# A change to a kernel

A Trainium2 kernel in raw Bass. Each change is traced through the code before it is run; then its result is given, and at the end why.

## The kernel

This version passes the check below. Parts that the changes do not touch are left out, as marked.

~~~python
import math
from contextlib import ExitStack
import concourse.bass as bass
from concourse import mybir
F32 = mybir.dt.float32
F16 = mybir.dt.float16
I32 = mybir.dt.int32
ALU = mybir.AluOpType
ACT = mybir.ActivationFunctionType
AX = mybir.AxisListType.X
P = 128
EPS = 1e-5
# ... lines 13 to 18 left out
HALF = 1536.0
# ... lines 20 to 25 left out
        self.sem, self.per = sem, per
    def count(self, row, n):
        return row * self.per + n
def build(nc, x, ctx_in, mask, g_x, g_f, Wq, bq, Wk, bk, Wv, bv, Wo, bo, ln_g, ln_b, res_scale,
          gate_w, gate_b, val_w, val_b, out_w, out_b, out):
    B, S, D = x.shape
    T = ctx_in.shape[1]
    F = gate_w.shape[0]
    NH = 16
    HD = D // NH
    KC = D // P
    FC = F // P
    NT = S // P
    CW = 512
    NCH = F // CW
    HPC = P // HD
    NPAIR = NH // 2
# ... lines 43 to 45 left out
    es = ExitStack()
    with es:
        es.enter_context(nc.allow_non_contiguous_dma(reason="small tables"))
        def sb(name, shape, dt=F32):
            return es.enter_context(nc.sbuf_tensor(name, shape, dt))
        def sem(name):
            return es.enter_context(nc.semaphore(name))
        def per_row(name, per):
            return Signal(sem(name), per)
# ... lines 55 to 70 left out
        def room(n, k=1):
            return arena[:, n * KC * D:(n + k) * KC * D]
        gs = room(0, 2).rearrange("p (t f) -> p t f", t=2)
        vs = room(2, 2).rearrange("p (t f) -> p t f", t=2)
        probs = room(4, 2).rearrange("p (j s) -> p j s", j=NPAIR)
        qT = room(6).rearrange("p (k s) -> p k s", k=KC)
# ... lines 77 to 79 left out
        cT_hi, cT_lo = high_low(7)
        hT_hi, hT_lo = high_low(8)
        resid = room(9).rearrange("p (t d) -> p t d", t=NT)
# ... lines 83 to 89 stand in the diff
        wq_hi, wq_lo, wo_hi, wo_lo = (sb(n, [P, KC, D], F16) for n in ("wq_hi", "wq_lo", "wo_hi", "wo_lo"))
        gate_bias = sb("gate_bias", [P, F])
        val_bias = sb("val_bias", [P, F])
        bo_b = sb("bo_b", [P, D])
        gamma_b = sb("gamma_b", [P, D])
# ... lines 95 to 102 stand in the diff
        xqT = sb("xqT", [P, 2, KC, P], F16)
        hidT = sb("hidT", [P, FC, P], F16)
        eye = sb("eye", [P, P])
        eye16 = sb("eye16", [P, P], F16)
        ones = sb("ones", [P, P])
        bq_c = sb("bq_c", [P, KC])
# ... lines 109 to 117 left out
        down_q = sb("down_q", [P, 1])
# ... lines 119 to 127 left out
        round_c = sb("round_c", [P, 2])
        minus_half = sb("minus_half", [P, 1])
        stats = sb("stats", [P, NT, 3, 6])
        mv = sb("mv", [P, NT, 3, 2])
        var_e = sb("var_e", [P, 3, NT])
        rstd = sb("rstd", [P, 3, NT])
# ... lines 134 to 140 left out
        hmax = sb("hmax", [P, NT, 2])
        hg = sb("hg", [P, NT])
# ... lines 143 to 152 stand in the diff
            return ap.bitcast(F16).rearrange("p (n two) -> p n two", two=2)[:, :, 0]
        s_tab = sem("tables_loaded")
# ... lines 155 to 157 left out
        s_zero = sem("blocks_zeroed")
# ... lines 159 to 173 left out
        s_met_sp, s_met_dve, s_met_pool = (sem(f"{e}_waits_met") for e in ("sync", "vector", "pool"))
# ... lines 175 to 179 left out
        mask_set = per_row("mask_set", 1)
        st1 = per_row("ln1_stats", NT)
        ag1 = per_row("ln1_mean_var", NT)
        ve1 = per_row("ln1_var_eps", NT)
        rs1 = per_row("ln1_rstd", NT)
        sh1 = per_row("ln1_shift", NT)
        h_ready = per_row("ln1_out", NT)
        h_tr = per_row("h_transposed", NT)
        hi_ready = per_row("hT_high_ready", NT)
        lo_ready = per_row("hT_low_ready", NT)
        q_done = per_row("q_product", KC)
        qT_ready = per_row("qT_ready", KC)
# ... lines 192 to 202 stand in the diff
        ln_ag = per_row("ln23_mean_var", 2 * NT)
# ... lines 204 to 207 left out
        x1_ready = per_row("x1_ready", NT)
# ... lines 209 to 213 left out
        xq_ready = per_row("x_rounded", NT)
        res_ready = per_row("resid_ready", NT)
        xq_tr = per_row("xq_transposed", NT)
        xqT_ready = per_row("xqT_ready", NT)
        g_done = per_row("gate_product", NT * NCH)
        v_done = per_row("val_product", NT * NCH)
        g_out = per_row("gate_copied", NT * NCH)
        v_out = per_row("val_copied", NT * NCH)
        silu_done = per_row("silu_done", NT * 2)
        hid_ready = per_row("hidden_ready", NT * 2)
        hm_ready = per_row("hidden_max", NT * 2)
        hg_ready = per_row("hidden_gamma", NT)
        hr_ready = per_row("hidden_gamma_inverse", NT)
        hs_ready = per_row("hidden_scales", NT)
        hq_ready = per_row("hidden_rounded", NT * 2)
        hid_tr = per_row("hidden_transposed", NT * 2)
        hidT_ready = per_row("hidT_ready", NT * 2)
        o_done = per_row("out_product", NT)
        y_ready = per_row("y_ready", NT)
        y_stored = [per_row(f"y_stored{t}", 16) for t in range(NT)]
        def wait(eng, signal, row, n):
            value = signal.count(row, n)
            if isinstance(value, int) and value <= 0:
                return
            eng.wait_ge(signal.sem, value)
        def wait_alone(eng, met, signal, row, n):
# ... lines 240 to 254 stand in the diff
            def bcast(ap, n):
                return ap.rearrange("(a n) -> a n", a=1).to_broadcast([P, n])
            sp.dma_start(blocks(ctx_raw), ctx_in.rearrange("b t d -> (b t) d")
# ... lines 258 to 277 left out
            sp.wait_ge(s_kv, 2)
            sp.dma_start(kT_dram.rearrange("p m b t -> p (m b t)"), kT_all).then_inc(s_kvd, 16)
            sp.dma_start(v_dram.rearrange("(r p) n -> p r n", p=P), blocks(v_all)).then_inc(s_kvd, 16)
            sp.wait_ge(s_wtr, W_GROUPS)
# ... lines 282 to 302 stand in the diff
                    if t >= 2 and att:
                        residual_x(a, t - 2)
                    if t == 0 and att:
                        wait_alone(sp, s_met_sp, sc_done, a - 1, NPAIR)
# ... lines 307 to 321 stand in the diff
            rows(sp, body)
            for t in range(NT):
                wait(sp, y_stored[t], B - 1, 16)
        @block.gpsimd
        def _(pool):
# ... lines 327 to 329 left out
            G.affine_select(out=eye[:], in_=eye[:], compare_op=ALU.not_equal, fill=1.0, base=0,
                            pattern=[[-1, P]], channel_multiplier=1).then_inc(s_eye, 1)
            pool.wait_ge(s_eye, 2)
            G.tensor_copy(eye16[:], eye[:]).then_inc(s_eye, 1)
# ... lines 334 to 339 stand in the diff
                                       bass.bass_isa.ReduceOp.max).then_inc(s_amax, 1)
            pool.wait_ge(s_const, 1)
            def update(row, t):
                wait(pool, xt_loaded[t % 2], row, 16 * (t // 2 + 1))
                G.tensor_tensor(xres[:, t % 2, :], xres[:, t % 2, :], beta_b[:], ALU.add).then_inc(xres_ready.sem, 1)
                for k in range(2):
# ... lines 346 to 370 stand in the diff
                    if ffn:
                        for h in range(2):
                            wait(pool, silu_done, b, 2 * t + h + 1)
                            wait(pool, v_out, b, NCH * t + 2 * h + 2)
# ... lines 375 to 391 stand in the diff
            A = nc.scalar
            act.wait_ge(s_tab, 16 * N_TABLES)
            A.activation(tanh_x[:], gates[:, 0:1], ACT.Tanh)
            A.activation(tanh_f[:], gates[:, 1:2], ACT.Tanh).then_inc(s_tanh, 1)
            for n, raw in enumerate((gate_raw, val_raw, out_raw)):
                act.wait_ge(s_wrec, n + 1)
                for c in range(W_CHUNKS):
# ... lines 399 to 423 stand in the diff
                    A.activation(xa[:, t % 2, :], xa[:, t % 2, :], ACT.Identity, scale=rstd[:, 0, t:t + 1],
                                 bias=shift1[:, t:t + 1]).then_inc(h_ready.sem, 1)
# ... lines 426 to 490 stand in the diff
            V = nc.vector
            step = [0]
            def then(ins):
                step[0] += 1
                ins.then_inc(s_step, 1)
# ... lines 496 to 506 stand in the diff
                then(V.tensor_scalar(one, src, -FMAX, -LIM, ALU.is_lt, ALU.mult))
                V.tensor_tensor(y, y, one, ALU.add)
                then(V.tensor_scalar(fin, src, 0.0, 0.0, ALU.mult, ALU.is_equal))
                then(V.copy_predicated(y, fin, src))
# ... lines 511 to 562 left out
            for n, raw in enumerate((gate_raw, val_raw, out_raw)):
# ... lines 564 to 573 left out
                for c in range(W_CHUNKS):
                    dve.wait_ge(s_wround, W_CHUNKS * n + c + 1)
                    cols = raw[:, c * F:(c + 1) * F]
                    V.tensor_scalar(cols, cols, ROUND + 1.0, ROUND - 1.0, ALU.min, ALU.max).then_inc(s_wclip, 1)
                if n == 0:
                    dve.wait_ge(s_kvd, 32)
                for g in range(W_GROUPS):
                    dve.wait_ge(s_wtr, W_GROUPS * n + g + 1)
# ... lines 582 to 618 stand in the diff
                    n = 2 * t + k + 1
                    V.bn_stats(stats[:, t, 1 + k, :], src).then_inc(ln_stat.sem, 1)
# ... lines 621 to 625 left out
                def delta_stats(row, t):
                    wait(dve, wo_done, row, t + 1)
                    V.scalar_tensor_tensor(out=delta[:], in0=psA[0][:], scalar=rs_down[:, 0:1], in1=bo_b[:],
                                           op0=ALU.mult, op1=ALU.add).then_inc(d_ready.sem, 1)
                    wait(dve, d_ready, row, t + 1)
                    mean_var(row, t, 0, delta[:])
                def new_x(row, t):
                    V.scalar_tensor_tensor(out=delta[:], in0=delta[:], scalar=mv[:, t, 1, 0:1], in1=gamma_b[:],
                                           op0=ALU.subtract, op1=ALU.mult).then_inc(sd_ready.sem, 1)
# ... lines 635 to 647 stand in the diff
                                    apply_absolute_value=True).then_inc(xm_ready.sem, 1)
# ... lines 649 to 659 left out
                def x_stats(t):
                    wait(dve, xa_loaded[t % 2], c, 16 * (t // 2 + 1))
                    V.bn_stats(stats[:, t, 0, :], xa[:, t % 2, :]).then_inc(st1.sem, 1)
                    wait_alone(dve, s_met_dve, st1, c, t + 1)
                    V.bn_aggr(mv[:, t, 0, :], stats[:, t, 0, :]).then_inc(ag1.sem, 1)
                    wait(dve, ag1, c, t + 1)
                    V.tensor_scalar(var_e[:, 0, t:t + 1], mv[:, t, 0, 1:2], EPS, None, ALU.add).then_inc(ve1.sem, 1)
                def x_shift(t):
                    wait(dve, rs1, c, t + 1)
                    V.scalar_tensor_tensor(out=shift1[:, t:t + 1], in0=mv[:, t, 0, 0:1], scalar=-1.0,
                                           in1=rstd[:, 0, t:t + 1], op0=ALU.mult, op1=ALU.mult).then_inc(sh1.sem, 1)
# ... lines 671 to 719 stand in the diff
            M = nc.tensor
# ... lines 721 to 751 left out
            for n, raw in enumerate((gate_raw, val_raw, out_raw)):
# ... lines 753 to 756 left out
                for g in range(W_GROUPS):
# ... lines 758 to 762 left out
                    for i in range(8):
                        if n < 2:
                            k, r = g // 2, 8 * (g % 2) + i
                            src = codes[:, r * D + k * P:r * D + (k + 1) * P]
                        else:
                            k, r = 2 * g + i // KC, i % KC
                            src = codes[:, r * F + k * P:r * F + (k + 1) * P]
# ... lines 770 to 776 stand in the diff
                    if i == 0:
                        wait(pe, xqT_ready, b, t + 1)
                    for ps, w, done, used in ((psG[i % 2], wg, g_done, g_out), (psV[i % 2], wv, v_done, v_out)):
                        if n > 2:
                            wait(pe, used, b, n - 2)
                        for k in range(KC):
# ... lines 783 to 811 stand in the diff
                    for n, (lhsT, rhs) in enumerate(pairs):
                        ins = M.matmul(ps[:], lhsT, rhs, start=(n == 0), stop=(n == len(pairs) - 1))
                    return ins
                def query(m):
                    if m == 0:
                        wait(pe, lo_ready, a, NT)
                    if m == 1:
                        wait(pe, d_ready, b, 2)
                    if m >= 2:
                        wait(pe, qT_ready, a, m - 1)
                    cols = slice(m * P, (m + 1) * P)
                    products(psA[(m + 1) % 2], [(w[:, k, cols], h[:, k, :]) for k in range(KC)
                                                for w, h in ((wq_hi, hT_hi), (wq_hi, hT_lo), (wq_lo, hT_hi))]
                             ).then_inc(q_done.sem, 1)
                def scores(j):
                    m, r = j // 2, (j % 2) * 2 * HD
                    if j == 0:
                        wait(pe, qT_ready, a, KC)
                        wait(pe, kv_loaded, a, 16 * 6)
                        if pre:
                            wait(pe, lo_ready, c, 1)
                    if j == 1:
                        wait(pe, d_ready, b, 3)
                    if j >= 2:
# ... lines 836 to 862 stand in the diff
                             ).then_inc(wo_done.sem, 1)
                def h_transpose(t):
                    wait(pe, h_ready, c, t + 1)
# ... lines 866 to 938 stand in the diff
W_GROUPS = 8
# ... lines 940 to 943 left out
def kernel(**inputs):
# ... lines 945 to 948 left out
    arrays, args = {}, []
    for name in _INS:
        a = np.atleast_1d(np.ascontiguousarray(inputs[name]))
        arrays[f"in_{name}"] = a
        args.append(nc.dram_tensor(f"in_{name}", a.shape, mybir.dt.from_np(a.dtype), kind="ExternalInput").ap())
# ... lines 954 to 957 left out
~~~

## The check

Each version is built for the chip and then run in the instruction-level simulator with its race detector on. The run must end, and the outputs must be finite and agree with the reference within bounds. A version can fail by a data race, a semaphore race, a deadlock, NaN or inf, wrong values, a read of memory that it has not written, or a refusal by the build. The simulator fills memory that was never written with NaN and refuses most reads of bytes that still belong to an earlier tile.

## Change 1, to the kernel above

~~~diff
--- before.py
+++ after.py
@@ -83,7 +83,7 @@
         xa = room(10)[:, 0:2 * D].rearrange("p (t d) -> p t d", t=2)
         xres = room(10)[:, 2 * D:].rearrange("p (t d) -> p t d", t=2)
         xq32 = room(11)[:, 0:2 * D].rearrange("p (t d) -> p t d", t=2)
-        den = room(11)[:, 2 * D:].rearrange("p (t d) -> p t d", t=2)
+        c_tok = room(11)[:, 2 * D:].rearrange("p (t d) -> p t d", t=2)
         gate_raw, val_raw, out_raw = room(0, 4), room(4, 4), room(0, 4)
         wq_raw, wo_raw = room(8), room(9)
         nan_a, nan_b = area(3), area(4)
@@ -95,8 +95,8 @@
         beta_b = sb("beta_b", [P, D])
         outb_b = sb("outb_b", [P, D])
         kcur = sb("kcur", [P, KC, 2 * T])
-        vcur = sb("vcur", [P, NPAIR, 2 * HD])
-        den_ones = sb("den_ones", [P, 2 * HD])
+        vcur = sb("vcur", [P, NPAIR, 2 * HD + 2])
+        den_inv = sb("den_inv", [P, NT, NH])
         delta = sb("delta", [P, D])
         x1 = sb("x1", [P, D])
         x1c = sb("x1c", [P, D])
@@ -143,10 +143,11 @@
         hr = sb("hr", [P, NT])
         hscale = sb("hscale", [P, NT])
         oscale = sb("oscale", [P, NT])
-        bank = [es.enter_context(nc.psum_tensor(f"bank{i}", [P, CW], F32)) for i in range(8)]
+        psum = es.enter_context(nc.psum_tensor("psum", [P, 8 * CW], F32))
+        bank = [psum[:, i * CW:(i + 1) * CW] for i in range(8)]
         psG, psV, psA = bank[0:2], bank[2:4], bank[4:6]
         psT, psO = bank[6], bank[7]
-        psPV = [(psA[0], psA[1]), (psV[0], psV[1])]
+        psPV = psum[:, 4 * CW:6 * CW].rearrange("p (j n) -> p j n", j=NPAIR)
         def half(b):
             return b[:, :].bitcast(F16)
         def low(ap):
@@ -192,11 +193,12 @@
         sc_done = per_row("scores_product", NPAIR)
         p_ready = per_row("exp_ready", NPAIR)
         p_clip = per_row("exp_bounded", NPAIR // 2)
-        pv_done = per_row("pv_product", KC)
-        den_ready = per_row("denominators_inverse", KC)
-        c_ready = per_row("attention_output", KC)
-        ch_ready = per_row("cT_high_ready", KC)
-        cl_ready = per_row("cT_low_ready", KC)
+        pv_done = per_row("pv_product", NT)
+        den_ready = per_row("denominators_inverse", NT)
+        c_ready = per_row("attention_output", NT)
+        c_tr = per_row("attention_output_transposed", NT)
+        ch_ready = per_row("cT_high_ready", NT)
+        cl_ready = per_row("cT_low_ready", NT)
         wo_done = per_row("wo_product", NT)
         d_ready = per_row("delta_ready", NT)
         ln_stat = per_row("ln23_stats", 2 * NT)
@@ -240,15 +242,17 @@
             wait(eng, signal, row, n)
             eng.sem_inc(met, 1)
         block = es.enter_context(nc.Block())
-        def before(row, t):
-            return (row, t) if t else (row - 1, NT)
+        def ahead(row, t, n):
+            return row + (t + n) // NT, (t + n) % NT
         def rows(eng, body):
-            body(-2, False, False, True)
-            body(-1, False, True, True)
-            with eng.Fori(0, B - 2) as b:
-                body(b, True, True, True)
-            body(B - 2, True, True, False)
-            body(B - 1, True, False, False)
+            body(-2, False, False, False, True)
+            body(-1, False, False, True, True)
+            body(0, False, True, True, True)
+            with eng.Fori(1, B - 2) as b:
+                body(b, True, True, True, True)
+            body(B - 2, True, True, True, False)
+            body(B - 1, True, True, False, False)
+            body(B, True, False, False, False)
         SETUP_BANKS = 6
         @block.sync
         def _(sp):
@@ -282,21 +286,17 @@
             sp.dma_start(out_raw.rearrange("p (r n) -> p r n", n=F),
                          out_w.rearrange("(r p) n -> p r n", p=P)).then_inc(s_wt[2], 16)
             sp.wait_ge(s_kvd, 32)
-            sp.wait_ge(s_zero, 1)
+            sp.wait_ge(s_zero, 3)
             def residual_x(row, t):
-                if t >= 2:
-                    wait_alone(sp, s_met_sp, x1_ready, row, t - 1)
-                else:
-                    wait_alone(sp, s_met_sp, x1_ready, row - 1, NT + t - 1)
+                last, u = ahead(row, t, -2)
+                wait_alone(sp, s_met_sp, x1_ready, last, u + 1)
                 sp.dma_start(xres[:, t % 2, :], x[row, t * P:(t + 1) * P, :]).then_inc(xt_loaded[t % 2].sem, 16)
-            def body(b, ffn, att, pre):
+            def body(b, prev, ffn, att, pre):
                 a, c = b + 1, b + 2
                 for t in range(NT):
                     if pre:
-                        if t >= 2:
-                            wait_alone(sp, s_met_sp, h_tr, c, t - 1)
-                        else:
-                            wait_alone(sp, s_met_sp, h_tr, c - 1, NT + t - 1)
+                        last, u = ahead(c, t, -2)
+                        wait_alone(sp, s_met_sp, h_tr, last, u + 1)
                         sp.dma_start(xa[:, t % 2, :], x[c, t * P:(t + 1) * P, :]).then_inc(xa_loaded[t % 2].sem, 16)
                     if t < 2 and ffn:
                         residual_x(b, t + 2)
@@ -307,15 +307,13 @@
                         for i in range(HPC):
                             sp.dma_start(kcur[HD * i:HD * (i + 1), :, (i % 2) * T:(i % 2 + 1) * T],
                                          kT_dram[HD * i:HD * (i + 1), :, a, :]).then_inc(kv_loaded.sem, 16)
-                        wait_alone(sp, s_met_sp, pv_done, a - 1, KC)
+                        wait_alone(sp, s_met_sp, pv_done, a - 1, NT)
                         for e in range(2):
                             src = v_dram.rearrange("(b t) (j e d) -> b t j e d", t=T, e=2, d=HD)
                             sp.dma_start(vcur[e * T:(e + 1) * T, :, e * HD:(e + 1) * HD],
                                          src[a, :, :, e, :]).then_inc(kv_loaded.sem, 16)
-                    if ffn and t:
-                        store(b, t - 1)
-                if ffn:
-                    store(b, NT - 1)
+                    if (t < 2 and prev) or (t >= 2 and ffn):
+                        store(*ahead(b, t, -2))
             def store(b, t):
                 wait_alone(sp, s_met_sp, y_ready, b, t + 1)
                 sp.dma_start(out[b, t * P:(t + 1) * P, :], resid[:, t, :]).then_inc(y_stored[t].sem, 16)
@@ -334,6 +332,10 @@
             G.memset(kcur[:], 0.0)
             G.memset(minus_half[:], -0.5)
             G.memset(vcur[:], 0.0).then_inc(s_zero, 1)
+            pool.wait_ge(s_zero, 1)
+            for e in range(2):
+                G.memset(vcur[e * T:(e + 1) * T, :, 2 * HD + e:2 * HD + e + 1], 1.0).then_inc(s_zero, 1)
+            pool.wait_ge(s_zero, 3)
             for n in range(3):
                 pool.wait_ge(s_amax1, n + 1)
                 G.partition_all_reduce(amax[:, n:n + 1], amax1[:, n:n + 1], P,
@@ -346,25 +348,23 @@
                     wait(pool, ln_ve, row, 2 * t + k + 1)
                     G.tensor_tensor(rstd[:, 1 + k, t:t + 1], var_e[:, 1 + k, t:t + 1], minus_half[:],
                                     ALU.pow).then_inc(ln_rs.sem, 1)
-                if t >= 2:
-                    wait_alone(pool, s_met_pool, xq_tr, row, t - 1)
-                else:
-                    wait_alone(pool, s_met_pool, xq_tr, row - 1, NT + t - 1)
+                last, u = ahead(row, t, -2)
+                wait_alone(pool, s_met_pool, xq_tr, last, u + 1)
                 wait_alone(pool, s_met_pool, xs_ready, row, t + 1)
                 G.tensor_scalar(xq32[:, t % 2, :], x1c[:], xscale[:, t:t + 1], ROUND, ALU.mult,
                                 ALU.add).then_inc(xq_ready.sem, 1)
                 wait(pool, y_stored[t], row - 1, 16)
                 G.tensor_tensor(resid[:, t, :], x1[:], outb_b[:], ALU.add).then_inc(res_ready.sem, 1)
-            def body(b, ffn, att, pre):
+            def body(b, prev, ffn, att, pre):
                 a, c = b + 1, b + 2
                 if att:
                     wait(pool, p_ready, a - 1, NPAIR)
                     G.tensor_copy(scur[:, 0:1], att_scale[:, bass.ds(a, 1)])
                     G.tensor_copy(scur[:, 1:2], att_bias[:, bass.ds(a, 1)]).then_inc(mask_set.sem, 1)
                 for t in range(NT):
-                    if ffn and t < NT - 1:
-                        update(b, t + 1)
-                    if pre and t < NT - 1:
+                    if (ffn and t < NT - 1) or (att and t == NT - 1):
+                        update(*ahead(b, t, 1))
+                    if pre:
                         wait(pool, ve1, c, t + 1)
                         G.tensor_tensor(rstd[:, 0, t:t + 1], var_e[:, 0, t:t + 1], minus_half[:],
                                         ALU.pow).then_inc(rs1.sem, 1)
@@ -375,17 +375,6 @@
                             cols = slice(h * F // 2, (h + 1) * F // 2)
                             G.tensor_tensor(vs[:, t % 2, cols], gs[:, t % 2, cols], vs[:, t % 2, cols],
                                             ALU.mult).then_inc(hid_ready.sem, 1)
-                    if att and t == NT - 1:
-                        for g in range(KC):
-                            wait(pool, ch_ready, a, g + 1)
-                            G.tensor_tensor(cT_lo[:, g, :], den[:, g % 2, :], cT_hi[:, g, :],
-                                            ALU.subtract).then_inc(cl_ready.sem, 1)
-                    if pre and t == NT - 1:
-                        wait(pool, ve1, c, t + 1)
-                        G.tensor_tensor(rstd[:, 0, t:t + 1], var_e[:, 0, t:t + 1], minus_half[:],
-                                        ALU.pow).then_inc(rs1.sem, 1)
-                    if att and t == NT - 1:
-                        update(a, 0)
             rows(pool, body)
         @block.scalar
         def _(act):
@@ -399,25 +388,23 @@
                     cols = raw[:, c * F:(c + 1) * F]
                     A.activation(cols, cols, ACT.Identity, scale=wrec[:, n:n + 1],
                                  bias=round_c[:, 0:1]).then_inc(s_wround, 1)
-            def body(b, ffn, att, pre):
+            def body(b, prev, ffn, att, pre):
                 a, c = b + 1, b + 2
-                def silu(t):
-                    for h in range(2):
-                        cols = slice(h * F // 2, (h + 1) * F // 2)
-                        wait(act, g_out, b, NCH * t + 2 * h + 2)
-                        A.activation(gs[:, t % 2, cols], gs[:, t % 2, cols],
-                                     ACT.Silu).then_inc(silu_done.sem, 1)
-                def quant(t):
-                    wait(act, hs_ready, b, t + 1)
+                def silu(t, h):
+                    cols = slice(h * F // 2, (h + 1) * F // 2)
+                    wait(act, g_out, b, NCH * t + 2 * h + 2)
+                    A.activation(gs[:, t % 2, cols], gs[:, t % 2, cols], ACT.Silu).then_inc(silu_done.sem, 1)
+                def quant(row, t):
+                    wait(act, hs_ready, row, t + 1)
                     for h in range(2):
                         cols = slice(h * F // 2, (h + 1) * F // 2)
                         A.activation(gs[:, t % 2, cols], vs[:, t % 2, cols], ACT.Identity,
                                      scale=hscale[:, t:t + 1], bias=round_c[:, 0:1]).then_inc(hq_ready.sem, 1)
-                def hidden_T(t):
-                    for h, src in enumerate((psT, psG[0])):
-                        wait(act, hid_tr, b, 2 * t + h + 1)
+                def hidden_T(row, t):
+                    for h in range(2):
+                        wait(act, hid_tr, row, 2 * t + h + 1)
                         A.activation(hidT[:, h * FC // 2:(h + 1) * FC // 2, :].rearrange("p k n -> p (k n)"),
-                                     half(src), ACT.Identity,
+                                     half(psO), ACT.Identity,
                                      bias=round_c[:, 1:2]).then_inc(hidT_ready.sem, 1)
                 def norm(t):
                     wait(act, sh1, c, t + 1)
@@ -426,65 +413,50 @@
                 def h_high(t):
                     wait(act, h_tr, c, t + 1)
                     A.copy(hT_hi[:, :, t * P:(t + 1) * P],
-                           psA[1][:, :].rearrange("p (k n) -> p k n", k=KC)).then_inc(hi_ready.sem, 1)
+                           psA[1].rearrange("p (k n) -> p k n", k=KC)).then_inc(hi_ready.sem, 1)
                 def exps(js):
                     for j in js:
                         wait(act, sc_done, a, j + 1)
                         A.activation(probs[:, j, :], psA[(j + 1) % 2][:], ACT.Exp, scale=scur[:, 0:1],
                                      bias=scur[:, 1:2]).then_inc(p_ready.sem, 1)
-                def c_high(g):
-                    wait(act, c_ready, a, g + 1)
-                    if g == 0:
+                def c_high(t):
+                    wait(act, c_tr, a, t + 1)
+                    if t == 0:
                         wait(act, wo_done, b, NT)
-                    A.copy(cT_hi[:, g, :], den[:, g % 2, :]).then_inc(ch_ready.sem, 1)
-                if att:
-                    for m in range(KC):
-                        wait(act, q_done, a, m + 1)
-                        A.activation(qT[:, m, :], psA[(m + 1) % 2][:], ACT.Identity, scale=down_q[:, 0:1],
-                                     bias=bq_c[:, m:m + 1]).then_inc(qT_ready.sem, 1)
-                if ffn:
-                    silu(0)
-                if pre:
-                    norm(0)
-                    h_high(0)
-                if att:
-                    wait(act, mask_set, a, 1)
-                    exps(range(0, NPAIR // 2))
-                if ffn:
-                    quant(0)
-                if att:
-                    exps(range(NPAIR // 2, NPAIR))
-                if ffn:
-                    silu(1)
-                if pre:
-                    norm(1)
-                if ffn:
-                    hidden_T(0)
-                if pre:
-                    h_high(1)
-                if ffn:
-                    quant(1)
-                    silu(2)
-                if pre:
-                    norm(2)
-                if ffn:
-                    hidden_T(1)
-                if pre:
-                    h_high(2)
-                if ffn:
-                    quant(2)
-                    silu(3)
-                if att:
-                    for g in range(KC):
-                        c_high(g)
-                if ffn:
-                    hidden_T(2)
-                if pre:
-                    norm(3)
-                    h_high(3)
-                if ffn:
-                    quant(3)
-                    hidden_T(3)
+                    A.copy(cT_hi[:, :, t * P:(t + 1) * P],
+                           psT.rearrange("p (k n) -> p k n", k=KC)).then_inc(ch_ready.sem, 1)
+                for t in range(NT):
+                    if att and t == 0:
+                        for m in range(KC):
+                            wait(act, q_done, a, m + 1)
+                            A.activation(qT[:, m, :], psA[(m + 1) % 2][:], ACT.Identity, scale=down_q[:, 0:1],
+                                         bias=bq_c[:, m:m + 1]).then_inc(qT_ready.sem, 1)
+                    last = ahead(b, t, -1)
+                    down = prev if t == 0 else ffn
+                    if att and t == 1:
+                        wait(act, mask_set, a, 1)
+                        exps(range(0, NPAIR // 2))
+                    if down:
+                        quant(*last)
+                    if att and t == 1:
+                        exps(range(NPAIR // 2, NPAIR))
+                    if att and t == 2:
+                        c_high(0)
+                    if ffn:
+                        silu(t, 0)
+                    if att and t == 2:
+                        c_high(1)
+                    if down:
+                        hidden_T(*last)
+                    if att and t == 2:
+                        c_high(2)
+                    if ffn:
+                        silu(t, 1)
+                    if att and t == 2:
+                        c_high(3)
+                    if pre:
+                        norm(t)
+                        h_high(t)
             rows(act, body)
         @block.vector
         def _(dve):
@@ -496,11 +468,7 @@
                 dve.wait_ge(s_step, step[0])
             V.memset(ones[:], 1.0)
             V.memset(round_c[:, 0:1], ROUND)
-            V.memset(round_c[:, 1:2], -HALF)
-            V.memset(den_ones[0:T, HD:2 * HD], 0.0)
-            V.memset(den_ones[T:P, 0:HD], 0.0)
-            V.memset(den_ones[0:T, 0:HD], 1.0)
-            then(V.memset(den_ones[T:P, HD:2 * HD], 1.0))
+            then(V.memset(round_c[:, 1:2], -HALF))
             def clean(y, src, one, two):
                 fin = two.bitcast(I32)
                 V.tensor_scalar(y, src, FMAX, LIM, ALU.is_gt, ALU.mult)
@@ -582,37 +550,40 @@
                     src = half(bank[g % SETUP_BANKS])
                     V.tensor_scalar(ternary[:, (n * W_GROUPS + g) * 1024:(n * W_GROUPS + g + 1) * 1024], src,
                                     -HALF, None, ALU.add).then_inc(s_wcopy, 1)
-            def body(b, ffn, att, pre):
+            def body(b, prev, ffn, att, pre):
                 a, c = b + 1, b + 2
                 def gate_val(t, n):
                     cols = slice(n * CW, (n + 1) * CW)
                     count = NCH * t + n + 1
+                    if n == 0:
+                        last, u = ahead(b, t, -2)
+                        wait(dve, hid_tr, last, 2 * u + 2)
                     wait(dve, g_done, b, count)
                     V.scalar_tensor_tensor(out=gs[:, t % 2, cols], in0=psG[n % 2][:], scalar=dgs[:, t:t + 1],
                                            in1=gate_bias[:, cols], op0=ALU.mult, op1=ALU.add).then_inc(g_out.sem, 1)
                     wait(dve, v_done, b, count)
                     V.scalar_tensor_tensor(out=vs[:, t % 2, cols], in0=psV[n % 2][:], scalar=dvs[:, t:t + 1],
                                            in1=val_bias[:, cols], op0=ALU.mult, op1=ALU.add).then_inc(v_out.sem, 1)
-                def hidden_scale(t):
+                def hidden_scale(row, t):
                     for h in range(2):
-                        wait(dve, hid_ready, b, 2 * t + h + 1)
+                        wait(dve, hid_ready, row, 2 * t + h + 1)
                         V.tensor_reduce(hmax[:, t, h:h + 1], vs[:, t % 2, h * F // 2:(h + 1) * F // 2], AX, ALU.max,
                                         apply_absolute_value=True).then_inc(hm_ready.sem, 1)
-                    wait(dve, hm_ready, b, 2 * t + 2)
+                    wait(dve, hm_ready, row, 2 * t + 2)
                     V.tensor_scalar(hg[:, t:t + 1], hmax[:, t, 0:1], hmax[:, t, 1:2], QEPS, ALU.max,
                                     ALU.max).then_inc(hg_ready.sem, 1)
-                    wait(dve, hg_ready, b, t + 1)
+                    wait(dve, hg_ready, row, t + 1)
                     V.reciprocal(hr[:, t:t + 1], hg[:, t:t + 1]).then_inc(hr_ready.sem, 1)
                     V.tensor_scalar(oscale[:, t:t + 1], hg[:, t:t + 1], deq[:, 2:3], None, ALU.mult)
-                    wait(dve, hr_ready, b, t + 1)
+                    wait(dve, hr_ready, row, t + 1)
                     V.tensor_scalar(hscale[:, t:t + 1], hr[:, t:t + 1], QMAX, None, ALU.mult).then_inc(hs_ready.sem, 1)
-                def result(t):
-                    wait(dve, o_done, b, t + 1)
-                    wait(dve, res_ready, b, t + 1)
+                def result(row, t):
+                    wait(dve, o_done, row, t + 1)
+                    wait(dve, res_ready, row, t + 1)
                     V.scalar_tensor_tensor(out=resid[:, t, :], in0=psO[:], scalar=oscale[:, t:t + 1],
                                            in1=resid[:, t, :], op0=ALU.mult, op1=ALU.add).then_inc(y_ready.sem, 1)
-                def xq_T(t):
-                    wait(dve, xq_tr, b, t + 1)
+                def xq_T(row, t):
+                    wait(dve, xq_tr, row, t + 1)
                     V.tensor_scalar(xqT[:, t % 2, :, :].rearrange("p k n -> p (k n)"), half(psT)[:, 0:D], -HALF, None,
                                     ALU.add).then_inc(xqT_ready.sem, 1)
                 def mean_var(row, t, k, src):
@@ -635,13 +606,15 @@
                     wait(dve, sd_ready, row, t + 1)
                     wait(dve, ln_rs, row, 2 * t + 1)
                     wait(dve, xres_ready, row, t + 1)
-                    wait(dve, res_ready, *before(row, t))
+                    last, u = ahead(row, t, -1)
+                    wait(dve, res_ready, last, u + 1)
                     V.scalar_tensor_tensor(out=x1[:], in0=delta[:], scalar=rstd[:, 1, t:t + 1], in1=xres[:, t % 2, :],
                                            op0=ALU.mult, op1=ALU.add).then_inc(x1_ready.sem, 1)
                     wait(dve, x1_ready, row, t + 1)
                     mean_var(row, t, 1, x1[:])
                 def input_scale(row, t):
-                    wait(dve, xq_ready, *before(row, t))
+                    last, u = ahead(row, t, -1)
+                    wait(dve, xq_ready, last, u + 1)
                     V.tensor_scalar(x1c[:], x1[:], mv[:, t, 2, 0:1], None, ALU.subtract).then_inc(xc_ready.sem, 1)
                     wait(dve, xc_ready, row, t + 1)
                     V.tensor_reduce(xmax[:, t:t + 1], x1c[:], AX, ALU.max,
@@ -671,49 +644,79 @@
                 def h_low(t):
                     wait(dve, hi_ready, c, t + 1)
                     V.tensor_tensor(hT_lo[:, :, t * P:(t + 1) * P],
-                                    psA[1][:, :].rearrange("p (k n) -> p k n", k=KC),
+                                    psA[1].rearrange("p (k n) -> p k n", k=KC),
                                     hT_hi[:, :, t * P:(t + 1) * P], ALU.subtract).then_inc(lo_ready.sem, 1)
                 def bound(i):
                     wait(dve, p_ready, a, 2 * i + 2)
                     both = probs[:, 2 * i:2 * i + 2, :]
                     V.tensor_scalar(both, both, EXP_HI, EXP_LO, ALU.min, ALU.max).then_inc(p_clip.sem, 1)
-                def attention_out(g):
-                    wait(dve, pv_done, a, g + 1)
-                    if g >= 2:
-                        wait(dve, cl_ready, a, g - 1)
-                    else:
-                        wait(dve, cl_ready, a - 1, KC + g - 1)
-                    V.reciprocal(den[:, g % 2, :], psPV[g % 2][1][:]).then_inc(den_ready.sem, 1)
-                    wait(dve, den_ready, a, g + 1)
-                    V.tensor_tensor(den[:, g % 2, :], psPV[g % 2][0][:], den[:, g % 2, :],
-                                    ALU.mult).then_inc(c_ready.sem, 1)
-                def slot(t, steps):
-                    for n in range(NCH):
-                        if ffn:
-                            gate_val(t, n)
-                        for on, do, *args in steps.get(n, ()):
-                            if on:
-                                do(*args)
-                if ffn:
-                    xq_T(0)
-                    delta_stats(b, 1)
-                slot(0, {0: [(ffn, new_x, b, 1)], 1: [(ffn, input_scale, b, 1)], 2: [(pre, x_stats, 0)],
-                         3: [(pre, x_shift, 0), (ffn, xq_T, 1), (pre, h_low, 0)]})
-                if ffn:
-                    delta_stats(b, 2)
-                slot(1, {0: [(ffn, new_x, b, 2)], 1: [(ffn, hidden_scale, 0)],
-                         2: [(ffn, input_scale, b, 2), (att, bound, 0)],
-                         3: [(pre, x_stats, 1), (att, bound, 1), (pre, x_shift, 1), (ffn, xq_T, 2),
-                             (att, bound, 2), (att, bound, 3), (ffn, result, 0), (pre, h_low, 1)]})
-                if ffn:
-                    delta_stats(b, 3)
-                slot(2, {0: [(ffn, new_x, b, 3)], 1: [(ffn, hidden_scale, 1)], 2: [(ffn, input_scale, b, 3)],
-                         3: [(pre, x_stats, 2), (ffn, xq_T, 3), (pre, x_shift, 2), (ffn, result, 1), (pre, h_low, 2)]})
-                slot(3, {1: [(ffn, hidden_scale, 2)],
-                         3: [(att, attention_out, g) for g in range(KC)] + [
-                             (pre, x_stats, 3), (ffn, result, 2), (pre, x_shift, 3), (att, delta_stats, a, 0),
-                             (ffn, hidden_scale, 3), (att, new_x, a, 0), (pre, h_low, 3), (att, input_scale, a, 0),
-                             (ffn, result, 3)]})
+                def attention_out(t):
+                    wait(dve, pv_done, a, t + 1)
+                    V.reciprocal(den_inv[:, t, :].rearrange("p (j e) -> p j e", e=2),
+                                 psPV[:, :, 2 * HD:2 * HD + 2]).then_inc(den_ready.sem, 1)
+                    last, u = ahead(a, t, -2)
+                    wait(dve, c_tr, last, u + 1)
+                    wait(dve, den_ready, a, t + 1)
+                    V.tensor_tensor(c_tok[:, t % 2, :].rearrange("p (j e d) -> p j e d", e=2, d=HD),
+                                    psPV[:, :, 0:2 * HD].rearrange("p j (e d) -> p j e d", e=2),
+                                    den_inv[:, t, :].rearrange("p (j e a) -> p j e a", e=2, a=1)
+                                    .to_broadcast([P, NPAIR, 2, HD]), ALU.mult).then_inc(c_ready.sem, 1)
+                def c_low(t):
+                    wait(dve, ch_ready, a, t + 1)
+                    cols = slice(t * P, (t + 1) * P)
+                    V.tensor_tensor(cT_lo[:, :, cols], psT.rearrange("p (k n) -> p k n", k=KC), cT_hi[:, :, cols],
+                                    ALU.subtract).then_inc(cl_ready.sem, 1)
+                for t in range(NT):
+                    nxt, last, older = (ahead(b, t, n) for n in (1, -1, -2))
+                    update = att if t == NT - 1 else ffn
+                    scale = prev if t == 0 else ffn
+                    done = prev if t < 2 else ffn
+                    out_now = att and t == 2
+                    if update:
+                        delta_stats(*nxt)
+                    if ffn:
+                        gate_val(t, 0)
+                    if out_now:
+                        attention_out(0)
+                    if done:
+                        result(*older)
+                    if update:
+                        new_x(*nxt)
+                    if scale:
+                        hidden_scale(*last)
+                    if ffn:
+                        gate_val(t, 1)
+                    if out_now:
+                        c_low(0)
+                        attention_out(1)
+                    if update:
+                        input_scale(*nxt)
+                    if ffn:
+                        gate_val(t, 2)
+                    if out_now:
+                        c_low(1)
+                        attention_out(2)
+                    if att and t == 1:
+                        bound(0)
+                        bound(1)
+                    if pre:
+                        x_stats(t)
+                    if ffn:
+                        gate_val(t, 3)
+                    if out_now:
+                        c_low(2)
+                        attention_out(3)
+                    if pre:
+                        x_shift(t)
+                    if att and t == 1:
+                        bound(2)
+                        bound(3)
+                    if out_now:
+                        c_low(3)
+                    if update:
+                        xq_T(*nxt)
+                    if pre:
+                        h_low(t)
             rows(dve, body)
         @block.tensor
         def _(pe):
@@ -770,7 +773,7 @@
                         ins = M.transpose(half(bank[g % SETUP_BANKS])[:, i * P:(i + 1) * P], src, eye16[:])
                     ins.then_inc(s_wtr, 1)
             pe.wait_ge(s_wcopy, 3 * W_GROUPS)
-            def body(b, ffn, att, pre):
+            def body(b, prev, ffn, att, pre):
                 a, c = b + 1, b + 2
                 def gate_val(t, i):
                     n = NCH * t + i + 1
@@ -783,29 +786,27 @@
                             ins = M.matmul(ps[:], xqT[:, t % 2, k, :], w[:, k, i * CW:(i + 1) * CW],
                                            start=(k == 0), stop=(k == KC - 1))
                         ins.then_inc(done.sem, 1)
-                def xq_transpose(t):
-                    wait(pe, xq_ready, b, t + 1)
+                def xq_transpose(row, t):
+                    wait(pe, xq_ready, row, t + 1)
                     codes = low(xq32[:, t % 2, :])
                     for k in range(KC):
                         ins = M.transpose(half(psT)[:, k * P:(k + 1) * P], codes[:, k * P:(k + 1) * P], eye16[:])
                     ins.then_inc(xq_tr.sem, 1)
-                def down(t):
+                def hidden_transpose(row, t, h):
                     codes = low(gs[:, t % 2, :])
-                    for h, ps in enumerate((psT, psG[0])):
-                        wait(pe, hq_ready, b, 2 * t + h + 1)
-                        if h == 0:
-                            wait(pe, xqT_ready, b, min(t + 3, NT))
-                        if h == 1:
-                            wait(pe, g_out, b, NCH * min(t + 1, NT - 1) + 3)
-                        for i in range(FC // 2):
-                            k = h * FC // 2 + i
-                            ins = M.transpose(half(ps)[:, i * P:(i + 1) * P], codes[:, k * P:(k + 1) * P], eye16[:])
-                        ins.then_inc(hid_tr.sem, 1)
-                    if t:
-                        wait(pe, y_ready, b, t)
+                    wait(pe, hq_ready, row, 2 * t + h + 1)
+                    if h == 0:
+                        last, u = ahead(row, t, -1)
+                        wait(pe, y_ready, last, u + 1)
+                    else:
+                        wait(pe, hidT_ready, row, 2 * t + 1)
+                    for i in range(FC // 2):
+                        k = h * FC // 2 + i
+                        ins = M.transpose(half(psO)[:, i * P:(i + 1) * P], codes[:, k * P:(k + 1) * P], eye16[:])
+                    ins.then_inc(hid_tr.sem, 1)
+                def down(row, t):
+                    wait(pe, hidT_ready, row, 2 * t + 2)
                     for k in range(FC):
-                        if k % (FC // 2) == 0:
-                            wait(pe, hidT_ready, b, 2 * t + k // (FC // 2) + 1)
                         ins = M.matmul(psO[:], hidT[:, k, :], wo2[:, k, :], start=(k == 0), stop=(k == FC - 1))
                     ins.then_inc(o_done.sem, 1)
                 def products(ps, pairs):
@@ -836,27 +837,30 @@
                         wait(pe, p_ready, a, j - 1)
                     M.matmul(psA[(j + 1) % 2][:], kcur[r:r + 2 * HD, m, :], qT[r:r + 2 * HD, m, :],
                              start=True, stop=True).then_inc(sc_done.sem, 1)
-                def weighted(g):
-                    if g == 0:
+                def weighted(t):
+                    if t == 0:
                         wait(pe, d_ready, b, NT)
                         if pre:
-                            wait(pe, lo_ready, c, 3)
+                            wait(pe, lo_ready, c, 2)
                         wait(pe, p_clip, a, NPAIR // 2)
-                    if g == 1 and ffn:
-                        wait(pe, v_out, b, NT * NCH)
-                    if g >= 2:
-                        wait(pe, c_ready, a, g - 1)
-                    values, sums = psPV[g % 2]
-                    for e in range(2):
-                        M.matmul(values[e * 2 * HD:(e + 1) * 2 * HD, :], vcur[:, 2 * g + e, :], probs[:, 2 * g + e, :],
-                                 start=True, stop=True)
-                    for e in range(2):
-                        ins = M.matmul(sums[e * 2 * HD:(e + 1) * 2 * HD, :], den_ones[:], probs[:, 2 * g + e, :],
+                    else:
+                        wait(pe, c_ready, a, t)
+                    for j in range(NPAIR):
+                        ins = M.matmul(psPV[:, j, 0:2 * HD + 2], probs[:, j, t * P:(t + 1) * P], vcur[:, j, :],
                                        start=True, stop=True)
                     ins.then_inc(pv_done.sem, 1)
+                def c_transpose(t):
+                    wait(pe, c_ready, a, t + 1)
+                    if t:
+                        wait(pe, cl_ready, a, t)
+                    else:
+                        wait(pe, xqT_ready, b, NT - 1)
+                    for k in range(KC):
+                        ins = M.transpose(psT[:, k * P:(k + 1) * P], c_tok[:, t % 2, k * P:(k + 1) * P], eye[:])
+                    ins.then_inc(c_tr.sem, 1)
                 def project(row, t):
                     if t == 0:
-                        wait(pe, cl_ready, row, KC)
+                        wait(pe, cl_ready, row, NT)
                     rows_t = slice(t * P, (t + 1) * P)
                     products(psA[0], [(o[:, k, rows_t], w[:, k, :]) for k in range(KC)
                                       for o, w in ((cT_hi, wo_hi), (cT_hi, wo_lo), (cT_lo, wo_hi))]
@@ -866,73 +870,48 @@
                     for k in range(KC):
                         ins = M.transpose(psA[1][:, k * P:(k + 1) * P], xa[:, t % 2, k * P:(k + 1) * P], eye[:])
                     ins.then_inc(h_tr.sem, 1)
-                if ffn:
-                    xq_transpose(0)
-                    project(b, 1)
-                if att:
-                    query(0)
-                    query(1)
-                for i in range(NCH):
-                    if ffn:
-                        gate_val(0, i)
-                    if att and i < 2:
-                        query(2 + i)
-                if ffn:
-                    xq_transpose(1)
-                if pre:
-                    if att:
-                        wait(pe, qT_ready, a, KC)
-                    h_transpose(0)
-                if ffn:
-                    if att:
-                        wait(pe, qT_ready, a, KC)
-                    else:
-                        wait(pe, d_ready, b, 2)
-                    project(b, 2)
-                for i in range(NCH):
-                    if ffn:
-                        gate_val(1, i)
-                    if att:
-                        scores(2 * i)
-                        scores(2 * i + 1)
-                if ffn:
-                    xq_transpose(2)
-                    down(0)
-                if pre:
-                    if att:
-                        wait(pe, p_ready, a, NPAIR)
-                    wait(pe, lo_ready, c, 1)
-                    h_transpose(1)
-                if ffn:
-                    if att:
-                        wait(pe, p_ready, a, NPAIR)
-                    else:
-                        wait(pe, d_ready, b, 3)
-                    project(b, 3)
+                for t in range(NT):
+                    nxt, last = ahead(b, t, 1), ahead(b, t, -1)
+                    update = att if t == NT - 1 else ffn
+                    finish = prev if t == 0 else ffn
+                    if update:
+                        if t == 1 and att:
+                            wait(pe, qT_ready, a, KC)
+                        if t == 2 and att:
+                            wait(pe, p_ready, a, NPAIR)
+                        if t == 3:
+                            wait(pe, c_ready, a, NT)
+                        project(*nxt)
                     for i in range(NCH):
-                        gate_val(2, i)
-                    xq_transpose(3)
-                    down(1)
-                if pre:
-                    wait(pe, lo_ready, c, 2)
-                    h_transpose(2)
-                if ffn:
-                    for i in range(NCH):
-                        gate_val(3, i)
-                if att:
-                    for g in range(KC):
-                        weighted(g)
-                if ffn:
-                    down(2)
-                if att:
-                    project(a, 0)
-                if pre:
-                    if att:
-                        wait(pe, c_ready, a, 3)
-                    wait(pe, lo_ready, c, 3)
-                    h_transpose(3)
-                if ffn:
-                    down(3)
+                        if ffn:
+                            gate_val(t, i)
+                        if att and t == 0:
+                            query(i)
+                        if att and t == 1:
+                            scores(2 * i)
+                            scores(2 * i + 1)
+                        if att and t == 2:
+                            weighted(i)
+                            if i:
+                                c_transpose(i - 1)
+                        if finish and i >= 2:
+                            hidden_transpose(*last, i - 2)
+                    if att and t == 2:
+                        c_transpose(NT - 1)
+                    if pre:
+                        if att and t == 0:
+                            wait(pe, qT_ready, a, KC)
+                        if att and t == 1:
+                            wait(pe, p_ready, a, NPAIR)
+                        if att and t == 2:
+                            wait(pe, c_ready, a, NT)
+                        h_transpose(t)
+                    if update:
+                        if att and t == 2:
+                            wait(pe, cl_ready, a, NT)
+                        xq_transpose(*nxt)
+                    if finish:
+                        down(*last)
             rows(pe, body)
 N_TABLES = 14
 W_CHUNKS = 4
~~~

### Trace

1. The hunks, in order.
- `den` in room(11) becomes `c_tok`, same bytes.
- `vcur` grows to 66 columns per pair, `den_ones` (256 B) goes, and `den_inv` (4*16*4 = 256 B) arrives; net +64 B.
- Eight PSUM tensors become one `psum` of 8 banks. `psPV` is banks 4 and 5 seen as [P, 8, 128].
- Signals: `pv_done`, `den_ready`, `c_ready`, `ch_ready`, `cl_ready` are per NT, and `c_tr` is new.
- `ahead` and a fourth flag `prev`; `rows` gains a peeled body(0) and a body(B).
- Sync: `s_zero` 3, stores two tiles late.
- Pool: ones columns, `update(*ahead(b, t, 1))`, and the cT_lo work removed.
- ACT: quant and hidden_T one tile late, c_high per token tile.
- DVE: new slot order, attention_out, c_low.
- PE: hidden transposes into `psO` inside the gate loop, `weighted`, `c_transpose`, a new slot order.

2. Shapes. `wk`-style indexing gives D=512, KC=NT=NCH=4, F=2048, NH=16, HD=32, NPAIR=8, T=64. `M.matmul(psPV[:, j, 0:2 * HD + 2], probs[:, j, t * P:(t + 1) * P], vcur[:, j, :]` has K=128, M=128, N=66, output starting at column 128*j. Four pairs share a bank and none crosses one. Each has `start=True`, which clears the bank's bits and not its data (the Trainium skill's PSUM page), and nothing accumulates afterwards. Legal.

3. Are the ones columns right and ordered? Rows e*64.. hold head e's keys, and column 64+e is 1 there and 0 elsewhere, so column 64+e sums head e. Pool waits `s_zero` 1 before the two memsets, and sync waits for 3 before it loads vcur. PE waits `kv_loaded`, which follows. Closed.

4. DVE operands. The reciprocal reads [P, 8, 2] over two banks; the Trainium skill's advanced page says one instruction may read several PSUM banks. The multiply has free dims (8, 2, 32), one PSUM input and an SBUF broadcast. Three free dims fit. c_tok order (j e d) is head 2j+e. c_transpose of fp32 with `eye` fills psT as [dim, k, token], matching `cT_hi[:, :, t * P:(t + 1) * P]`.

5. psA reuse. h_transpose(t) lost its `lo_ready` wait. Is h_low(t-1) finished? h_transpose waits `h_ready` from norm(t), which waits `sh1` from x_shift(t), which follows h_low(t-1) on the strict FIFO VectorE queue. Scores(0) waits `lo_ready` 1, weighted(0) waits `lo_ready` 2 and `d_ready` NT, and weighted(t) waits `c_ready` t. h_transpose(2) waits `c_ready` NT. Closed.

6. psT and psO. c_transpose(0) waits `xqT_ready` 3, the copy of tile 2. Later ones wait `cl_ready`, and xq_transpose(b,3) waits `cl_ready` NT. hidden_transpose h=0 waits `y_ready` of the tile before, h=1 waits the first `hidT_ready`, and down waits the second. Closed. gate_val n=1 has no `used` wait, but `xqT_ready(b,1)` comes from xq_T(b,0), after DVE's last gate_val of the earlier row. Closed.

7. Body(-2) and body(-1): finish and down are False everywhere, so PE needs no `hq_ready`. In body(-1), queries run with `lo_ready(0,4)`, and q_done and qT_ready alternate. `project(0, 0)` at t=3 needs `cl_ready(0,4)`, which the c_high/c_low chain supplies. These end.

8. Body(0), prev False. At t=0 finish is False, so queries 0..3 pass freely and ACT's four q copies complete.
At t=1 PE runs, for i=2, scores(4), scores(5), hidden_transpose((0,0),0). The last waits `hq_ready` value 1. ACT runs exps(0..3), then quant(0,0), then exps(4..7). Scores 0..3 are already issued, so quant is reached: the split of the exps serves this. hs_ready needs hidden_scale(0,0) on DVE after delta_stats(0,2), gate 0 and new_x, all available.

9. Body(0), t=2. Could c_high and hidden_T lock?
- ACT order: quant(0,1), c_high(0), silu(2,0), c_high(1), hidden_T(0,1), c_high(2), silu(2,1), c_high(3).
- PE order: weighted(0); weighted(1), c_transpose(0); weighted(2), c_transpose(1), hidden h=0; weighted(3), c_transpose(2), hidden h=1; c_transpose(3).
- c_high(1) needs c_transpose(1), which is before hidden h=0. c_transpose(2) needs c_low(1), which needs c_high(1). hidden_T is then fed by both transposes, and c_high(2) follows.

`y_ready(0,1)` comes from result(0,0) after attention_out(0). It runs.

10. Body(0), t=3: last=(0,2), so quant(0,2) brings `hq_ready` to 6 (tiles 0, 1, 2 at two each). Tile (0,3) is left for body(1), t=0, where last=(0,3).

11. Body(1) (first loop trip), prev, ffn and att True, t=0. The same question as in step 8, for queries.
- PE, i=2: gate_val(0,2), `query(i)` = query(2), then `if finish and i >= 2: hidden_transpose(*last, i - 2)` = hidden_transpose((0,3), 0). It executes `wait(pe, hq_ready, row, 2 * t + h + 1)`: row 0, value 7. query(3) comes only at i=3, behind this wait on the same queue.
- ACT, t=0: the first block is `for m in range(KC): wait(act, q_done, a, m + 1)` with a=2. For m=3 the value is 2*4+4 = 12. Only after that loop comes `if down: quant(*last)`, the sole place where quant(0,3) is issued.
- `q_done` after query(2) is 11, since query(3) has not issued. `hq_ready` is 6.

PE waits for 7, which needs quant(0,3); ACT waits for 12, which needs query(3). Neither engine passes a wait out of order.

12. Could another increment free it? `hq_ready.sem` is incremented only in quant and `q_done.sem` only in query; both are positive values, so `wait` does not skip them. The DVE supply of hs_ready(0,3) does not matter, because ACT stands ahead of quant. query(2) itself passes: it needs qT_ready(2,1), given after query(0). So the cycle is reached on every schedule.

13. Remaining places, briefly. gs and vs reuse is guarded by `wait(dve, hid_tr, last, 2 * u + 2)`. c_tok reuse is guarded by `c_tr` two tiles back. Stores feed `y_stored` before Pool reuses resid. The 64 B of growth is small. No earlier fault appears in the printed lines of bodies -2 to 0.

14. Weighing. The slot orders for scores and attention outputs interleave soundly, but the query slot does not: PE places a hidden transpose before query(3), while ACT places the quantisation it needs after the copy of query(3). This is certain and independent of timing. No race or wrong value is found before it. The forecast is a hang at the first row with both `prev` and `att` set.

Verdict before the run: it deadlocks (chance of passing: 3 in 100).

### Result

The version deadlocked.

~~~text
DeadlockException: Deadlock detected!
simulate(): machine quiescent with 11 timeline(s) still parked — deadlock:
  Core 0: PE waits for ACT, ACT waits for PE.
  The program has branches, so an instruction said to be still to come may never run.
  Core 0: PE is stuck at I-5825 (FusedRegOps, just before kernel.py:805): hidden_rounded (Sem185) is 6 and must be >= 7. ACT I-1050 (Activation, kernel.py:401) would add 1, but comes 2 instructions after I-1042, where ACT is stuck; 25 more instructions would add to it.
  Core 0: ACT is stuck at I-1042 (Activation, kernel.py:432): q_product (Sem146) is 11 and must be >= 12. PE I-4242 (Matmult, kernel.py:814) adds 1 on each pass of its loop, and PE is stuck in that loop at I-5825; 7 more instructions would add to it.
  Core 0: SP is stuck at I-263 (EventSemaphore, just before kernel.py:319): y_ready (Sem189) is 3 and must be >= 4. DVE I-2146 (TensorScalarPtr, kernel.py:583) adds 1 on each pass of its loop, and DVE is s
~~~

## Trying a fix

Step 11 found this: PE's `hidden_rounded` 6 against 7 is `hq_ready`, ACT's `q_product` 11 against 12 is `q_done`, and SP's `y_ready` 3 against 4 follows. ACT must reach `quant` before its copy of query 3; splitting the copies supplies that and keeps PE's slots.

~~~diff
--- before.py
+++ after.py
@@ -426,10 +426,12 @@
                     A.copy(cT_hi[:, :, t * P:(t + 1) * P],
                            psT.rearrange("p (k n) -> p k n", k=KC)).then_inc(ch_ready.sem, 1)
+                def q_out(ms):
+                    for m in ms:
+                        wait(act, q_done, a, m + 1)
+                        A.activation(qT[:, m, :], psA[(m + 1) % 2][:], ACT.Identity, scale=down_q[:, 0:1],
+                                     bias=bq_c[:, m:m + 1]).then_inc(qT_ready.sem, 1)
                 for t in range(NT):
                     if att and t == 0:
-                        for m in range(KC):
-                            wait(act, q_done, a, m + 1)
-                            A.activation(qT[:, m, :], psA[(m + 1) % 2][:], ACT.Identity, scale=down_q[:, 0:1],
-                                         bias=bq_c[:, m:m + 1]).then_inc(qT_ready.sem, 1)
+                        q_out(range(0, KC - 1))
                     last = ahead(b, t, -1)
                     down = prev if t == 0 else ffn
@@ -439,4 +441,6 @@
                     if down:
                         quant(*last)
+                    if att and t == 0:
+                        q_out(range(KC - 1, KC))
                     if att and t == 1:
                         exps(range(NPAIR // 2, NPAIR))
~~~

Copies 0 to 2 need only queries 0 to 2, so `quant` runs, the first hidden transpose passes, and query 3 feeds the last copy before `hidden_T`. Counts and copy order stay, and `h_transpose` still waits for `qT_ready` KC. The slots at t=1 and t=2 already interleave. The remaining risk is a race or an error in an unexecuted row, including the new body(B), that the hang hid; no such fault shows in the printed lines. Chance of passing: 82 in 100.

The patched version passed the check.

The pass confirms that all rows now end, with outputs in bounds and no race reported, so the hidden risk named in the forecast did not show; the patched version was not run on a chip. The patch cures the fault and leaves PE's order and every count alone. Where `prev` and `att` both hold, the last query copy now stands behind `quant(*last)` and its `hs_ready` wait; PE's order already places query 3 behind a hidden transpose that needs that `quant`.

## Why change 1 failed

The rule: where two in-order engines feed each other, neither may place a wait ahead of the increment that the other needs to reach the increment which ends that wait. It comes from the code and the message.

Before the change, `down(3)` and `quant(3)` closed their own row, and no hidden transpose stood between PE's queries, so ACT could copy all four in one block.

A chip would hang too (not run): the Trainium skill's page on debugging hangs lists unsatisfiable semaphore waits as a cause, and neither engine issues the later instruction that the other needs past the wait that stands before it in its queue.

The trace in hindsight. The verdict before the run was right. Step 11 decided it, by setting PE's slot order against ACT's block order. Step 10's count and step 12's search for another incrementer hold on recount. Step 2's D=512, F=2048 and T=64 are inferred, as the input shapes are not printed; the deadlock follows from NT, NCH and KC all being 4. The first result settles that PE and ACT get through bodies -2 to 0, as steps 7 to 10 argued, because both stop at values of the body after. The closures in steps 5 and 6 also fit the patched version, which passes and leaves those waits unchanged.

To carry over. When work is moved one tile later across a row boundary, write out each engine's order for the first row that has both the carried-over tile and the new row's work, and check that no wait on one engine precedes the increment that the other needs to reach the increment which ends that wait.
